# A change to a kernel

A Trainium2 kernel in Tile for eight cores. Each change is traced through the code before it is run; then its result is given, and at the end why.

## The inputs

From the reference program:

~~~python
kernel_name = 'mk_seq_postln_d1_jaxref_r4_66ff6c'
~~~

The reference program's inputs, by name, type and shape, before any split over the cores:

~~~text
L0_attn_hidden_states: bfloat16 [1, 2048, 512]
L0_attn_w_qa: bfloat16 [384, 512]
L0_attn_q_a_ln_w: bfloat16 [384]
L0_attn_w_qb: bfloat16 [3072, 384]
L0_attn_w_kva: bfloat16 [192, 512]
L0_attn_kv_a_ln_w: bfloat16 [128]
L0_attn_w_kvb: bfloat16 [4096, 128]
L0_attn_w_o: bfloat16 [512, 2048]
L0_ffn_weight: bfloat16 [512, 512]
L0_ffn_scale_weight: bfloat16 [512]
L0_ffn_bias: bfloat16 [512]
~~~

## The kernel

This version passes the check below. Lines that stand in the diff are not repeated here, as marked.

~~~python
import numpy as np
import concourse.bass as bass
from concourse import mybir
F32 = mybir.dt.float32
BF16 = mybir.dt.bfloat16
ACT = mybir.ActivationFunctionType
ALU = mybir.AluOpType
AX = mybir.AxisListType
GROUPS = [list(range(8))]
def input_shard_spec():
    return {}
def _tables():
    import ml_dtypes
    inv_freq = 1.0 / 10000.0 ** (np.arange(0, 64, 2, dtype=np.float32) / 64)
    t = np.arange(2048, dtype=np.float32)
    fr = np.outer(t, inv_freq.astype(np.float32)).astype(np.float32)
    cos, sin = np.cos(fr), np.sin(fr)
    ktab = np.concatenate([cos, sin], axis=1).reshape(8, 2, 128, 64).transpose(0, 2, 1, 3).reshape(8, 128, 128)
    qtab = np.zeros((8, 2, 128, 256), np.float32)
    for i in range(8):
        rows = np.arange(256) * 8 + i
        c, s = cos[rows].T, sin[rows].T
        qtab[i] = np.concatenate([c, c, c, c], axis=0), np.concatenate([s, s, s, s], axis=0)
    k = np.arange(128)[:, None]
    j = np.arange(16)[None, :]
    mask = np.stack([(k <= 8 * j + i) for i in range(8)]).astype(np.float32)
    cmn = np.eye(128).astype(ml_dtypes.bfloat16)
    rank = np.broadcast_to(np.arange(8, dtype=np.float32)[:, None, None], (8, 128, 16))
    percore = np.concatenate([ktab, mask, rank, qtab[:, 0], qtab[:, 1]], axis=2).astype(ml_dtypes.bfloat16)
# ... lines 30 to 36 stand in the diff
    x = ins["L0_attn_hidden_states"]
    w_qa, w_qb = ins["L0_attn_w_qa"], ins["L0_attn_w_qb"]
    w_kva, w_kvb, w_o = ins["L0_attn_w_kva"], ins["L0_attn_w_kvb"], ins["L0_attn_w_o"]
    q_ln, kv_ln = ins["L0_attn_q_a_ln_w"], ins["L0_attn_kv_a_ln_w"]
    f_w, f_s, f_b = ins["L0_ffn_weight"], ins["L0_ffn_scale_weight"], ins["L0_ffn_bias"]
    out = outs[0]
    FULL = 2048
    LMIN, LMAX = 2.0 ** -60, 2.0 ** 60
    SCALE = 192.0 ** -0.5
    with (
        tc.tile_pool(name="cst", bufs=1) as cst,
# ... lines 48 to 56 stand in the diff
        cmn = cst.tile([128, 128], BF16, name="cmn")
        ident = cmn[:]
        xq = cst.tile([128, 2, 512], BF16, name="xq")
        wqa = cst.tile([128, 3, 512], BF16, name="wqa")
        ctab = cst.tile([128, 672], BF16, name="ctab")
        kt = ctab[:, 0:128].rearrange("p (b d) -> p b d", b=2)
        mk, rank_col, qcos, qsin = ctab[:, 128:144], ctab[:, 144:145], ctab[:, 160:416], ctab[:, 416:672]
        kvln = cst.tile([128, 128], BF16, name="kvln")
        qln = cst.tile([128, 3], BF16, name="qln")
        wqbn = cst.tile([128, 16, 384], BF16, name="wqbn")
        wqbp = cst.tile([128, 8, 384], BF16, name="wqbp")
        wkb = cst.tile([128, 16, 128], BF16, name="wkb")
        wvl = cst.tile([128, 2, 128], BF16, name="wvl")
# ... lines 70 to 137 stand in the diff
                                 start=(k == 0), stop=(k == 3))
        ssk = wrk.tile([128, 2], F32, name="ssk")
        junk = wr1.tile([128, 128], F32, name="junk")
        for b in range(2):
            nc.scalar.activation(junk[:], kv[:, b, 0:128], ACT.Square, accum_out=ssk[:, b:b + 1])
        rk = wrk.tile([128, 2], F32, name="rk")
        nc.scalar.activation(rk[:], ssk[:], ACT.Ln, bias=eps6[:], scale=1.0 / 128)
        nc.scalar.activation(rk[:], rk[:], ACT.Exp, scale=-0.5)
# ... lines 146 to 189 stand in the diff
        nc.scalar.activation(rq[:], ssq[:], ACT.Ln, bias=eps6[:], scale=1.0 / 384)
# ... lines 191 to 259 stand in the diff
            rs = wrk.tile([128, 1], F32, name="bnrs")
            nc.vector.bn_stats(st[:], y)
            nc.vector.bn_aggr(mv[:], st[:])
# ... lines 263 to 407 stand in the diff
                inc = cc.remote_dma_broadcast_einops(zall[:], zo[:], remote_sem=recv, repeat="R p f -> S p R f")
                cc.wait_inc(recv, inc, acquire=[zall[:]])
            nc.sync.dma_start(
# ... lines 411 to 419 stand in the diff
~~~

## The check

Each version is built for the chip and then run in the instruction-level simulator with its race detector on. The run must end, and the outputs must be finite and agree with the reference within bounds. A version can fail by a data race, a semaphore race, a deadlock, NaN or inf, wrong values, a read of memory that it has not written, or a refusal by the build. The simulator fills memory that was never written with NaN and refuses most reads of bytes that still belong to an earlier tile. Tile gives a tile its slot at its first write; tiles of one tag take their slots in the order in which the code first writes them, while other ready work may be reordered; a deadlock over slots is found when the kernel is built. The race detector takes semaphore waits and drains, with what follows from them, as order. Queue order serves between TensorE's matmuls and transposes, except in the row-tile case below; on another engine it does not order a compute instruction's write after an earlier compute instruction's read, whatever the distance. It also counts as data races, when nothing orders them, two engines on one PSUM bank and 32-partition quadrant, reads included; two matmuls from different row tiles of one tiling mode into one bank and quadrant; and two Pool instructions in which different Q7 cores both read or both write the same 16 partitions, the cores being counted from each operand's start partition. A wait on an engine's compute instruction covers its earlier compute instructions. Most reads of SBUF or PSUM bytes last written under another tensor's name are refused, padding included.

## Change 1, to the kernel above

~~~diff
--- before.py
+++ after.py
@@ -30,7 +30,6 @@
     return cmn, percore
 def kernel(tc, ins, outs):
     nc = tc.nc
-    pid = nc.partition_id()
     cmn_np, percore_np = _tables()
     cmn_d = nc.inline_tensor(cmn_np, name="cmntab")
     percore_d = nc.inline_tensor(percore_np, name="coretab")
@@ -48,9 +47,9 @@
         tc.tile_pool(name="wrk", bufs=2) as wrk,
         tc.tile_pool(name="wr1", bufs=1) as wr1,
         tc.tile_pool(name="pp", bufs=3) as pp,
-        tc.psum_pool(name="psS", bufs=2) as psS,
-        tc.psum_pool(name="psO", bufs=1) as psO,
-        tc.psum_pool(name="psM", bufs=2) as psM,
+        tc.psum_pool(name="psS", bufs=4) as psS,
+        tc.psum_pool(name="psO", bufs=2) as psO,
+        tc.psum_pool(name="psM", bufs=1) as psM,
     ):
         xkv = cst.tile([128, 2, 512], BF16, name="xkv")
         wkva = cst.tile([128, 2, 512], BF16, name="wkva")
@@ -70,68 +69,65 @@
         wol = cst.tile([128, 4, 256], BF16, name="wol")
         fw = cst.tile([128, 4, 512], BF16, name="fw")
         fs = cst.tile([128, 4], BF16, name="fs")
-        fb = cst.tile([128, 512], BF16, name="fb")
+        fb = cst.tile([1, 512], BF16, name="fb")
         eps6 = cst.tile([128, 1], F32, name="eps6")
         eps5 = cst.tile([128, 1], F32, name="eps5")
         ones = cst.tile([128, 128], BF16, name="ones")
+        warm = cst.tile([128, 512], BF16, name="warm")
         nc.scalar.preload_act_table_set("natural_log_exp_and_others")
         nc.vector.memset(ones[:], 1.0)
+        nc.vector.memset(warm[:], 0.0)
         nc.vector.memset(eps6[:], 1e-6)
         nc.vector.memset(eps5[:], 1e-5)
+        nc.sync.dma_start(out=wkva[:, 0, :], in_=w_kva[0:128, :])
+        nc.sync.dma_start(out=wkva[0:64, 1, :], in_=w_kva[128:192, :])
+        nc.gpsimd.dma_start(out=cmn[:], in_=cmn_d[:, :])
+        nc.gpsimd.dma_start(out=kvln[:], in_=kv_ln[:].unsqueeze(0).partition_broadcast(128))
+        nc.gpsimd.dma_start(out=qln[:], in_=q_ln[:].rearrange("(j p) -> p j", p=128))
+        pid = nc.partition_id()
         xrow = x[0]
         xint = xrow.rearrange("(b p i) d -> i p b d", b=2, p=128, i=8)
         xblk = xrow.rearrange("(i b p) d -> i p b d", i=8, b=2, p=128)
         nc.sync.dma_start(out=xkv[:], in_=xblk[bass.ds(pid, 1)].squeeze(0))
-        nc.gpsimd.dma_start(out=cmn[:], in_=cmn_d[:, :])
-        nc.sync.dma_start(out=wkva[:, 0, :], in_=w_kva[0:128, :])
-        nc.sync.dma_start(out=wkva[0:64, 1, :], in_=w_kva[128:192, :])
+        nc.sync.dma_start(out=wqa[:], in_=w_qa[:, :].rearrange("(j p) d -> p j d", p=128))
         nc.sync.dma_start(out=xq[:], in_=xint[bass.ds(pid, 1)].squeeze(0))
         nc.sync.dma_start(out=ctab[:], in_=percore_d[bass.ds(pid, 1)].squeeze(0))
-        nc.gpsimd.dma_start(out=kvln[:], in_=kv_ln[:].unsqueeze(0).partition_broadcast(128))
-        nc.gpsimd.dma_start(out=qln[:], in_=q_ln[:].rearrange("(j p) -> p j", p=128))
-        nc.sync.dma_start(out=wqa[:], in_=w_qa[:, :].rearrange("(j p) d -> p j d", p=128))
         wqb3 = w_qb[:, :].rearrange("(h r) q -> r h q", r=192)
         wqbe = w_qb[:, :].rearrange("(p e r) q -> e r p q", e=2, r=192)
         wkvb3 = w_kvb[:, :].rearrange("(h r) q -> r h q", r=256)
-        for g in range(4):
-            hs = slice(4 * g, 4 * g + 4)
-            nc.sync.dma_start(out=wqbn[:, hs, :], in_=wqb3[0:128, hs, :])
-            nc.sync.dma_start(out=wkb[:, hs, :], in_=wkvb3[0:128, hs, :])
+        def load_heads(eng, lo, n):
+            hs = slice(lo, lo + n)
+            ps = slice(lo // 2, (lo + n) // 2)
+            eng.dma_start(out=wqbn[:, hs, :], in_=wqb3[0:128, hs, :])
+            eng.dma_start(out=wkb[:, hs, :], in_=wkvb3[0:128, hs, :])
             for e in range(2):
-                nc.sync.dma_start(out=wqbp[64 * e:64 * e + 64, 2 * g:2 * g + 2, :], in_=wqbe[e, 128:192, 2 * g:2 * g + 2, :])
-        nc.sync.dma_start(
-            out=wvl[:],
-            in_=w_kvb[:, :].rearrange("(i h r) q -> i r h q", i=8, h=2, r=256)[bass.ds(pid, 1)].squeeze(0)[128:256],
-        )
-        nc.sync.dma_start(
-            out=wol[:],
-            in_=w_o[:, :].rearrange("(t p) (i c) -> i p t c", p=128, i=8)[bass.ds(pid, 1)].squeeze(0),
-        )
-        nc.sync.dma_start(out=fw[:], in_=f_w[:, :].rearrange("(t p) d -> p t d", p=128))
-        nc.sync.dma_start(out=fs[:], in_=f_s[:].rearrange("(t p) -> p t", p=128))
-        nc.sync.dma_start(out=fb[:], in_=f_b[:].unsqueeze(0).partition_broadcast(128))
-        def copy(i, out, in_):
-            if i % 2:
-                nc.vector.tensor_copy(out, in_)
-            else:
-                nc.scalar.copy(out, in_)
+                eng.dma_start(out=wqbp[64 * e:64 * e + 64, ps, :], in_=wqbe[e, 128:192, ps, :])
+        load_heads(nc.sync, 0, 4)
+        load_heads(nc.sync, 4, 4)
+        wt = psS.tile([128, 512], F32, name="S")
+        for _ in range(9):
+            nc.tensor.matmul(wt[:], lhsT=ones[:], rhs=warm[:], start=True, stop=True)
         def transpose_x(src, name):
-            ps = psM.tile([128, 4, 256], BF16, name="m")
-            for b in range(2):
-                for k in range(4):
-                    nc.tensor.transpose(ps[:, k, b * 128:(b + 1) * 128], src[:, b, k * 128:(k + 1) * 128], ident)
             dst = cst.tile([128, 4, 256], BF16, name=name)
-            nc.vector.tensor_copy(dst[:, 0:2], ps[:, 0:2])
-            nc.scalar.copy(dst[:, 2:4], ps[:, 2:4])
+            for half in range(2):
+                ps = psS.tile([128, 2, 256], BF16, name="S")
+                for k in range(2):
+                    for b in range(2):
+                        c = 2 * half + k
+                        nc.tensor.transpose(ps[:, k, b * 128:(b + 1) * 128], src[:, b, c * 128:(c + 1) * 128], ident)
+                if half:
+                    nc.scalar.copy(dst[:, 2:4], ps[:])
+                else:
+                    nc.vector.tensor_copy(dst[:, 0:2], ps[:])
             return dst
-        xkvT = transpose_x(xkv, "xkvT")
         wkvaT = cst.tile([128, 4, 192], BF16, name="wkvaT")
-        ps = psM.tile([128, 4, 192], BF16, name="m")
+        ps = psO.tile([128, 4, 192], BF16, name="o")
         for k in range(4):
             nc.tensor.transpose(ps[:, k, 0:128], wkva[:, 0, k * 128:(k + 1) * 128], ident)
             nc.tensor.transpose(ps[:, k, 128:192], wkva[0:64, 1, k * 128:(k + 1) * 128], ident[0:64, 0:64])
         nc.vector.tensor_copy(wkvaT[:], ps[:])
-        kv = psM.tile([128, 2, 192], F32, name="m")
+        xkvT = transpose_x(xkv, "xkvT")
+        kv = psO.tile([128, 2, 192], F32, name="o")
         for b in range(2):
             for k in range(4):
                 nc.tensor.matmul(kv[:, b, :], lhsT=xkvT[:, k, b * 128:(b + 1) * 128], rhs=wkvaT[:, k, :],
@@ -146,44 +142,61 @@
         pay = cst.tile([128, 768], BF16, name="pay")
         payK = pay[:, 0:512].rearrange("p (a b k) -> p a b k", a=2, b=2)
         payV = pay[:, 512:768].rearrange("p (b v) -> p b v", b=2)
-        for b in range(2):
-            nc.vector.scalar_tensor_tensor(payV[:, b, :], kv[:, b, 0:128], rk[:, b:b + 1], kvln[:], ALU.mult, ALU.mult)
         t1 = wr1.tile([128, 2, 2, 32], F32, name="t1")
         t2 = wr1.tile([128, 2, 2, 32], F32, name="t2")
         kp = kv[:, :, 128:192].rearrange("p b (a d) -> p b a d", a=2)
-        kh = wr1.tile([128, 2, 128], BF16, name="kh")
-        for a in range(2):
-            nc.vector.tensor_mul(t1[:, :, a], kp[:, :, a], kt[:, :, 0:32])
-            nc.vector.tensor_mul(t2[:, :, a], kp[:, :, 1 - a], kt[:, :, 32:64])
-        nc.vector.tensor_sub(kh[:, :, 0:32], t1[:, :, 0], t2[:, :, 0])
-        nc.vector.tensor_add(kh[:, :, 32:64], t1[:, :, 1], t2[:, :, 1])
-        nc.vector.tensor_copy(kh[:, :, 64:96], kh[:, :, 32:64])
-        nc.vector.tensor_scalar_mul(kh[:, :, 96:128], kh[:, :, 0:32], -1.0)
-        ps = psM.tile([128, 2, 2, 128], BF16, name="m")
+        kh = wr1.tile([128, 2, 4, 32], BF16, name="kh")
+        nc.vector.tensor_mul(t1[:], kp, kt[:, :, 0:32].unsqueeze(2).broadcast_to([128, 2, 2, 32]))
+        nc.vector.tensor_mul(t2[:], kp, kt[:, :, 32:64].unsqueeze(2).broadcast_to([128, 2, 2, 32]))
+        nc.vector.tensor_sub(kh[:, :, 0], t1[:, :, 0], t2[:, :, 1])
+        nc.vector.tensor_add(kh[:, :, 1], t1[:, :, 1], t2[:, :, 0])
+        nc.vector.tensor_add(kh[:, :, 2], t1[:, :, 1], t2[:, :, 0])
+        nc.vector.tensor_sub(kh[:, :, 3], t2[:, :, 1], t1[:, :, 0])
+        ps = psM.tile([128, 2, 128], BF16, name="m")
         for b in range(2):
-            nc.tensor.transpose(ps[:, 0, b, :], payV[:, b, :], ident)
-            nc.tensor.transpose(ps[:, 1, b, :], kh[:, b, :], ident)
-        nc.vector.tensor_copy(payK[:], ps[:])
+            nc.tensor.transpose(ps[:, b, :], kh[:, b].rearrange("p a d -> p (a d)"), ident)
+        nc.vector.tensor_copy(payK[:, 1], ps[:])
+        ps = psM.tile([128, 2, 128], BF16, name="y")
+        for b in range(2):
+            nc.vector.scalar_tensor_tensor(payV[:, b, :], kv[:, b, 0:128], rk[:, b:b + 1], kvln[:], ALU.mult, ALU.mult)
+            nc.tensor.transpose(ps[:, b, :], payV[:, b, :], ident)
+        nc.vector.tensor_copy(payK[:, 0], ps[:])
         kvall = cst.tile([128, 8, 768], BF16, name="kvall")
         with tc.collective(replica_groups=GROUPS, shared_outs=[kvall[:]], sems=1) as cc:
             (recv,) = cc.sems
             inc = cc.remote_dma_broadcast_einops(kvall[:], pay[:], remote_sem=recv, repeat="R p f -> S p R f")
+            with tc.issue_after(cc.last_trigger.ins):
+                load_heads(nc.gpsimd, 8, 4)
+                load_heads(nc.gpsimd, 12, 4)
+                nc.gpsimd.dma_start(
+                    out=wvl[:],
+                    in_=w_kvb[:, :].rearrange("(i h r) q -> i r h q", i=8, h=2, r=256)[bass.ds(pid, 1)].squeeze(0)[128:256],
+                )
+                nc.gpsimd.dma_start(
+                    out=wol[:],
+                    in_=w_o[:, :].rearrange("(t p) (i c) -> i p t c", p=128, i=8)[bass.ds(pid, 1)].squeeze(0),
+                )
+                nc.gpsimd.dma_start(out=fs[:], in_=f_s[:].rearrange("(t p) -> p t", p=128))
+                nc.gpsimd.dma_start(out=fb[:], in_=f_b[:].unsqueeze(0))
+                nc.gpsimd.dma_start(out=fw[:], in_=f_w[:, :].rearrange("(t p) d -> p t d", p=128))
             cc.wait_inc(recv, inc, acquire=[kvall[:]])
-        xqT = transpose_x(xq, "xqT")
         wqaT = cst.tile([128, 4, 384], BF16, name="wqaT")
         for j in range(3):
-            ps = psM.tile([128, 4, 128], BF16, name="m")
+            ps = psS.tile([128, 4, 128], BF16, name="S")
             for k in range(4):
                 nc.tensor.transpose(ps[:, k, :], wqa[:, j, k * 128:(k + 1) * 128], ident)
-            copy(j, wqaT[:, :, j * 128:(j + 1) * 128], ps[:])
-        cq = psS.tile([128, 4, 256], F32, name="S")
+            (nc.vector.tensor_copy if j == 1 else nc.scalar.copy)(wqaT[:, :, j * 128:(j + 1) * 128], ps[:])
+        xqT = transpose_x(xq, "xqT")
+        sq = wr1.tile([128, 3, 256], BF16, name="sq")
+        ssq = psM.tile([128, 256], F32, name="m")
+        cqs = []
         for j in range(3):
+            cq = psS.tile([128, 256], F32, name="S")
+            cqs.append(cq)
             for k in range(4):
-                nc.tensor.matmul(cq[:, j, :], lhsT=wqaT[:, k, j * 128:(j + 1) * 128], rhs=xqT[:, k, :],
+                nc.tensor.matmul(cq[:], lhsT=wqaT[:, k, j * 128:(j + 1) * 128], rhs=xqT[:, k, :],
                                  start=(k == 0), stop=(k == 3))
-        sq = wr1.tile([128, 3, 256], BF16, name="sq")
-        nc.scalar.activation(sq[:], cq[:, 0:3, :], ACT.Square)
-        ssq = psM.tile([128, 256], F32, name="m")
+            nc.scalar.activation(sq[:, j], cq[:], ACT.Square)
         for j in range(3):
             nc.tensor.matmul(ssq[:], lhsT=ones[:], rhs=sq[:, j, :], start=(j == 0), stop=(j == 2))
         rq = wr1.tile([128, 256], F32, name="rq")
@@ -191,69 +204,221 @@
         nc.scalar.activation(rq[:], rq[:], ACT.Exp, scale=-0.5)
         cqn = cst.tile([128, 3, 256], BF16, name="cqn")
         for j in range(3):
-            nc.vector.scalar_tensor_tensor(cqn[:, j, :], cq[:, j, :], qln[:, j:j + 1], rq[:], ALU.mult, ALU.mult)
+            nc.vector.scalar_tensor_tensor(cqn[:, j, :], cqs[j][:], qln[:, j:j + 1], rq[:], ALU.mult, ALU.mult)
         wc = cst.tile([128, 3, 16, 128], BF16, name="wc")
         wp = cst.tile([128, 3, 8, 128], BF16, name="wp")
-        qn = cst.tile([128, 2, 8, 256], BF16, name="qn")
-        qp = cst.tile([128, 2, 8, 256], BF16, name="qp")
-        for g in range(4):
-            pt = psM.tile([128, 2, 3, 128], BF16, name="m")
+        qn = cst.tile([128, 16, 256], BF16, name="qn")
+        qp = cst.tile([128, 8, 2, 256], BF16, name="qp")
+        qpv = qp[:].rearrange("d p e q -> d (p e) q")
+        turn = [0]
+        def bank(shape, dt, hot):
+            turn[0] += 1
+            names = ("m", "y") if not hot else ("m", "S", "y", "S")
+            n = names[turn[0] % len(names)]
+            return (psS if n == "S" else psM).tile(shape, dt, name=n)
+        def proj_wp(g, hot):
+            pt = bank([128, 2, 3, 128], BF16, hot)
             for p in range(2):
                 for j in range(3):
                     nc.tensor.transpose(pt[:, p, j], wqbp[:, 2 * g + p, j * 128:(j + 1) * 128], ident)
             nc.vector.tensor_copy(wp[:, :, 2 * g:2 * g + 2, :].rearrange("c j p d -> c p j d"), pt[:])
-            for p in range(2):
-                ps = psS.tile([128, 2, 512], F32, name="S")
-                for e in range(2):
-                    for j in range(3):
-                        nc.tensor.matmul(ps[:, e, j * 128:(j + 1) * 128],
-                                         lhsT=wqbn[:, 4 * g + 2 * p + e, j * 128:(j + 1) * 128],
-                                         rhs=wkb[:, 4 * g + 2 * p + e, :], start=True, stop=True)
-                for e in range(2):
-                    copy(e, wc[:, :, 4 * g + 2 * p + e, :], ps[:, e, 0:384].rearrange("c (j d) -> c j d", j=3))
-            pe = psM.tile([128, 2, 256], F32, name="m")
+        def proj_wc(h, hot):
+            ps = bank([128, 3, 128], F32, hot)
+            for j in range(3):
+                nc.tensor.matmul(ps[:, j, :], lhsT=wqbn[:, h, j * 128:(j + 1) * 128], rhs=wkb[:, h, :], start=True,
+                                 stop=True)
+            (nc.vector.tensor_copy if h % 2 else nc.scalar.copy)(wc[:, :, h, :], ps[:])
+        def proj_qp(g, hot):
+            pe = bank([128, 2, 256], F32, hot)
             for p in range(2):
                 for j in range(3):
                     nc.tensor.matmul(pe[:, p], lhsT=wp[:, j, 2 * g + p, :], rhs=cqn[:, j, :], start=(j == 0),
                                      stop=(j == 2))
+            qe = wrk.tile([128, 2, 256], BF16, name="qe")
+            nc.scalar.copy(qe[:], pe[:])
             for e in range(2):
-                src = pe[64 * e:64 * e + 64]
                 for d, tab in ((0, qcos), (1, qsin)):
-                    nc.vector.tensor_mul(qp[64 * d:64 * d + 64, e, 2 * g:2 * g + 2, :], src,
+                    nc.vector.tensor_mul(qp[64 * d:64 * d + 64, 2 * g:2 * g + 2, e, :], qe[64 * e:64 * e + 64],
                                          tab[64 * e:64 * e + 64].unsqueeze(1).broadcast_to([64, 2, 256]))
-            for p in range(2):
-                pq = psM.tile([128, 2, 256], F32, name="m")
-                for e in range(2):
-                    for j in range(3):
-                        nc.tensor.matmul(pq[:, e, :], lhsT=wc[:, j, 4 * g + 2 * p + e, :], rhs=cqn[:, j, :],
-                                         start=(j == 0), stop=(j == 2))
-                nc.scalar.copy(qn[:, :, 2 * g + p, :], pq[:])
+        def proj_qn(h, hot):
+            pq = bank([128, 2, 256], F32, hot)
+            for e in range(2):
+                for j in range(3):
+                    nc.tensor.matmul(pq[:, e, :], lhsT=wc[:, j, h + e, :], rhs=cqn[:, j, :], start=(j == 0),
+                                     stop=(j == 2))
+            (nc.vector.tensor_copy if (h // 2) % 2 else nc.scalar.copy)(qn[:, h:h + 2, :], pq[:])
+        for g in range(2):
+            proj_wp(g, True)
+            for h in range(4):
+                proj_wc(4 * g + h, True)
+        for g in range(2):
+            proj_qp(g, True)
+            proj_qn(4 * g, True)
+            proj_qn(4 * g + 2, True)
         woT = wr1.tile([128, 2, 512], BF16, name="Pn")
-        for h in range(2):
-            ps = psM.tile([128, 512], BF16, name="m")
+        wovl = cst.tile([128, 2, 512], BF16, name="wovl")
+        wov = cst.tile([128, 16, 512], BF16, name="wov")
+        fwT = cst.tile([128, 4, 512], BF16, name="fwT")
+        fws = wr1.tile([128, 4, 512], BF16, name="far")
+        def wo_t(h):
+            ps = bank([128, 512], BF16, False)
             for t in range(4):
                 nc.tensor.transpose(ps[:, t * 128:(t + 1) * 128], wol[:, t, h * 128:(h + 1) * 128], ident)
-            copy(h, woT[:, h, :], ps[:])
-        wovl = cst.tile([128, 2, 512], BF16, name="wovl")
-        for h in range(2):
-            ps = psM.tile([128, 512], F32, name="m")
+            nc.vector.tensor_copy(woT[:, h, :], ps[:])
+        def wov_mm(h):
+            ps = bank([128, 512], F32, False)
             nc.tensor.matmul(ps[:], lhsT=wvl[:, h, :], rhs=woT[:, h, :], start=True, stop=True)
-            copy(h, wovl[:, h, :], ps[:])
-        wov = cst.tile([128, 8, 1024], BF16, name="wov")
-        with tc.collective(replica_groups=GROUPS, shared_outs=[wov[:]], sems=1) as cc:
-            (recv,) = cc.sems
-            inc = cc.remote_dma_broadcast_einops(wov[:], wovl[:].rearrange("p h d -> p (h d)"), remote_sem=recv,
-                                                 repeat="R p f -> S p R f")
-            cc.wait_inc(recv, inc, acquire=[wov[:]])
-        fwT = cst.tile([128, 4, 512], BF16, name="fwT")
-        fws = wr1.tile([128, 4, 512], BF16, name="far")
-        for t in range(4):
+            nc.vector.tensor_copy(wovl[:, h, :], ps[:])
+        def wov_send():
+            with tc.collective(replica_groups=GROUPS, shared_outs=[wov[:]], sems=1) as cc:
+                (recv,) = cc.sems
+                inc = cc.remote_dma_broadcast_einops(wov[:].rearrange("p (r h) d -> p r (h d)", r=8),
+                                                     wovl[:].rearrange("p h d -> p (h d)"), remote_sem=recv,
+                                                     repeat="R p f -> S p R f")
+                cc.wait_inc(recv, inc, acquire=[wov[:]])
+        def ffn_scale(t):
             nc.vector.tensor_scalar_mul(fws[:, t, :], fw[:, t, :], fs[:, t:t + 1])
-        for k in range(4):
-            ps = psM.tile([128, 512], BF16, name="m")
+        def ffn_t(k):
+            ps = bank([128, 512], BF16, False)
             for t in range(4):
                 nc.tensor.transpose(ps[:, t * 128:(t + 1) * 128], fws[:, t, k * 128:(k + 1) * 128], ident)
-            copy(k, fwT[:, k, :], ps[:])
+            nc.vector.tensor_copy(fwT[:, k, :], ps[:])
+        fill = []
+        for g in (2, 3):
+            fill.append([lambda g=g: proj_wp(g, False)])
+            for h in range(0, 4, 2):
+                fill.append([lambda h=4 * g + h: proj_wc(h, False), lambda h=4 * g + h + 1: proj_wc(h, False)])
+            fill.append([lambda g=g: proj_qp(g, False)])
+            fill.append([lambda h=4 * g: proj_qn(h, False)])
+            fill.append([lambda h=4 * g + 2: proj_qn(h, False)])
+        fill.append([lambda: wo_t(0), lambda: wo_t(1)])
+        fill.append([lambda: wov_mm(0), lambda: wov_mm(1), wov_send])
+        for t in range(4):
+            fill.append([lambda t=t: ffn_scale(t)])
+        for t in range(4):
+            fill.append([lambda t=t: ffn_t(t)])
+        groups = [(1, (0, 1)), (1, (2, 3)), (0, (0, 1)), (0, (2,)), (0, (3,))]
+        acc_t, o_t, oT_t, cnt_t, y_t, z_t = {}, {}, {}, {}, {}, {}
+        def emit_scores(u):
+            pair, quads, kb = u
+            n = len(quads)
+            q0 = max(0, 16 * (kb - 8 * pair))
+            qs = slice(128 * pair + q0, 128 * pair + 128)
+            KT = kvall[:, kb // 2, (kb % 2) * 128:(kb % 2) * 128 + 128]
+            KP = kvall[:, kb // 2, 256 + (kb % 2) * 128:256 + (kb % 2) * 128 + 128]
+            Ss = [psS.tile([128, 4, 128], F32, name="S") for _ in quads]
+            for S, qd in zip(Ss, quads):
+                nc.tensor.matmul(S[:, :, q0:], lhsT=KT, rhs=qn[:, 4 * qd:4 * qd + 4, qs], start=True, stop=False)
+            for S, qd in zip(Ss, quads):
+                nc.tensor.matmul(S[:, :, q0:], lhsT=KP, rhs=qpv[:, 4 * qd:4 * qd + 4, qs], start=False, stop=True)
+            P = pp.tile([128, n, 4, 128], BF16, name="P%d" % n)
+            for i, S in enumerate(Ss):
+                nc.scalar.activation(P[:, i, :, q0:], S[:, :, q0:], ACT.Exp, scale=SCALE)
+            if kb >= 8 * pair:
+                Pd = P[:, :, :, q0:q0 + 16].rearrange("p g h q -> p (g h) q")
+                nc.vector.tensor_mul(Pd, Pd, mk.unsqueeze(1).broadcast_to([128, 4 * n, 16]))
+            return P
+        def emit_pv(u, P):
+            pair, quads, kb = u
+            n = len(quads)
+            q0 = max(0, 16 * (kb - 8 * pair))
+            nkb = 8 * pair + 8
+            V = kvall[:, kb // 2, 512 + (kb % 2) * 128:512 + (kb % 2) * 128 + 128]
+            if kb == 0:
+                acc_t[u[:2]] = wrk.tile([128, n, 4, 128], BF16, name="acc%d" % n)
+                for qd in quads:
+                    o_t[pair, qd] = psO.tile([128, 4, 128], F32, name="o")
+            acc = acc_t[u[:2]]
+            if kb == 0:
+                nc.vector.tensor_copy(acc[:], P[:])
+            else:
+                nc.vector.tensor_add(acc[:, :, :, q0:], acc[:, :, :, q0:], P[:, :, :, q0:])
+            for i, qd in enumerate(quads):
+                nc.tensor.matmul(o_t[pair, qd][:, :, q0:], lhsT=V, rhs=P[:, i, :, q0:], start=(kb == 0),
+                                 stop=(kb == nkb - 1), skip_group_check=True)
+            if kb == nkb - 1:
+                for i, qd in enumerate(quads):
+                    finish_quad(pair, qd, acc[:, i])
+        def o_proj(pair, oT, heads, first=False, last=False, again=False):
+            if first:
+                y_t[pair] = psM.tile([128, 512], F32, name="m" if again else "y")
+                nc.tensor.matmul(y_t[pair][:], lhsT=ident, rhs=xq[:, pair, :], start=True, stop=False)
+            for h in heads:
+                nc.tensor.matmul(y_t[pair][:], lhsT=oT[:, h, :], rhs=wov[:, h, :], start=False,
+                                 stop=(last and h == heads[-1]))
+        def finish_quad(pair, qd, acc):
+            if qd == 0:
+                oT_t[pair] = wrk.tile([128, 16, 128], BF16, name="oT")
+                cnt_t[pair] = wrk.tile([1, 4], F32, name="cnt")
+            oT = oT_t[pair]
+            tail = pair == 0 and qd == 3
+            ob = o_t[pair, qd]
+            if not tail:
+                ob = wrk.tile([128, 4, 128], F32, name="ob")
+                (nc.vector.tensor_copy if qd % 2 else nc.scalar.copy)(ob[:], o_t[pair, qd][:])
+            lp = psM.tile([128, 4, 128], F32, name="m")
+            nc.tensor.matmul(lp[:], lhsT=ones[:], rhs=acc, start=True, stop=True)
+            lc = wrk.tile([128, 4, 128], F32, name="lc")
+            nc.vector.tensor_scalar(lc[:], lp[:], LMIN, LMAX, ALU.max, ALU.min)
+            ri = wrk.tile([128, 4, 128], F32, name="ri")
+            nc.scalar.activation(ri[:], lc[:], ACT.Ln)
+            nc.scalar.activation(ri[:], ri[:], ACT.Exp, scale=-1.0)
+            bad = wr1.tile([1, 4, 128], F32, name="bad")
+            nc.vector.scalar_tensor_tensor(bad[:], lp[0:1], 1.0, lc[0:1], ALU.mult, ALU.is_equal,
+                                           accum_out=cnt_t[pair][:, qd:qd + 1])
+            nc.vector.tensor_mul(oT[:, 4 * qd:4 * qd + 4, :], ob[:], ri[:])
+            if pair == 0 and qd:
+                o_proj(pair, oT, range(4 * qd - 4 if qd == 1 else 4 * qd, 4 * qd + 4), first=(qd == 1), last=(qd == 3))
+            if qd == 3:
+                if pair == 1:
+                    o_proj(pair, oT, range(16), first=True, last=True)
+                rest(pair)
+                good_f = wrk.tile([1, 1], F32, name="good_f")
+                nc.vector.reduce_sum(out=good_f[:], in_=cnt_t[pair][:], axis=AX.X)
+                good = wrk.tile([1, 1], mybir.dt.int32, name="good")
+                nc.vector.tensor_copy(good[:], good_f[:])
+                z_t[pair] = z_t[pair], good
+        def exact_attention(pair, oT):
+            nk = 1024 * (pair + 1)
+            far = wr1.tile([128, 1024], F32, name="far")
+            nc.gpsimd.iota(far[:], pattern=[[1, 1024]], base=0, channel_multiplier=-8,
+                           allow_small_or_imprecise_dtypes=True)
+            rank_f = wrk.tile([128, 1], F32, name="rank_f")
+            nc.vector.tensor_copy(rank_f[:], rank_col)
+            nc.vector.tensor_scalar(far[:], far[:], rank_f[:], -3.0e38, ALU.is_gt, ALU.mult)
+            for h in range(16):
+                qs = slice(128 * pair, 128 * pair + 128)
+                Sx = wr1.tile([128, 2048], F32, name="Sx")
+                for c in range(2 * pair + 2):
+                    S = psS.tile([128, 512], F32, name="S")
+                    r = 2 * c
+                    nc.tensor.matmul(S[:], lhsT=qn[:, h, qs], rhs=kvall[:, r:r + 2, 0:256], start=True, stop=False)
+                    nc.tensor.matmul(S[:], lhsT=qpv[:, h, qs], rhs=kvall[:, r:r + 2, 256:512], start=False, stop=True)
+                    dst = Sx[:, 512 * c:512 * c + 512]
+                    if c >= 2 * pair:
+                        nc.vector.tensor_add(dst, S[:], far[:, 512 * (c - 2 * pair):512 * (c - 2 * pair) + 512])
+                    else:
+                        nc.vector.tensor_copy(dst, S[:])
+                m = wrk.tile([128, 1], F32, name="mx")
+                nc.vector.reduce_max(out=m[:], in_=Sx[:, 0:nk], axis=AX.X)
+                nc.vector.tensor_scalar_sub(Sx[:, 0:nk], Sx[:, 0:nk], m[:])
+                l = wrk.tile([128, 1], F32, name="lx")
+                nc.scalar.activation(Sx[:, 0:nk], Sx[:, 0:nk], ACT.Exp, scale=SCALE, accum_out=l[:])
+                nc.vector.reciprocal(l[:], l[:])
+                Pn = wr1.tile([128, 2048], BF16, name="Pn")
+                nc.vector.tensor_scalar_mul(Pn[:, 0:nk], Sx[:, 0:nk], l[:])
+                o = psO.tile([128, 4, 128], F32, name="o")
+                for c in range(nk // 512):
+                    tp = psM.tile([128, 4, 128], BF16, name="m")
+                    for b in range(4):
+                        nc.tensor.transpose(tp[:, b, :], Pn[:, 512 * c + 128 * b:512 * c + 128 * b + 128], ident)
+                    PT = wrk.tile([128, 4, 128], BF16, name="PT")
+                    nc.vector.tensor_copy(PT[:], tp[:])
+                    for b in range(4):
+                        kb = 4 * c + b
+                        nc.tensor.matmul(o[:, 0, :], lhsT=kvall[:, kb // 2, 512 + (kb % 2) * 128:640 + (kb % 2) * 128],
+                                         rhs=PT[:, b, :], start=(kb == 0), stop=(kb == nk // 128 - 1))
+                nc.vector.tensor_copy(oT[:, h, :], o[:, 0, :])
         def layer_norm(y, o):
             st = wrk.tile([128, 6], F32, name="bnst")
             mv = wrk.tile([128, 2], F32, name="bnmv")
@@ -263,145 +428,30 @@
             nc.scalar.activation(rs[:], mv[:, 1:2], ACT.Ln, bias=eps5[:])
             nc.scalar.activation(rs[:], rs[:], ACT.Exp, scale=-0.5)
             nc.vector.tensor_scalar(o[:], y, mv[:, 0:1], rs[:], ALU.subtract, ALU.mult)
-        units = []
-        for pair in (1, 0):
-            for e in range(2):
-                for kb in range(8 * pair + 8):
-                    units.append((pair, e, kb))
-        acc_t, o_t, oT_t, cnt_t = {}, {}, {}, {}
-        def emit_scores(u):
-            pair, e, kb = u
-            q0 = max(0, 16 * (kb - 8 * pair))
-            qs = slice(128 * pair + q0, 128 * pair + 128)
-            KT = kvall[:, kb // 2, (kb % 2) * 128:(kb % 2) * 128 + 128]
-            KP = kvall[:, kb // 2, 256 + (kb % 2) * 128:256 + (kb % 2) * 128 + 128]
-            S = psS.tile([128, 2, 4, 128], F32, name="S")
-            for g in range(2):
-                nc.tensor.matmul(S[:, g, :, q0:], lhsT=KT, rhs=qn[:, e, 4 * g:4 * g + 4, qs], start=True, stop=False)
-            for g in range(2):
-                nc.tensor.matmul(S[:, g, :, q0:], lhsT=KP, rhs=qp[:, e, 4 * g:4 * g + 4, qs], start=False, stop=True)
-            P = pp.tile([128, 2, 4, 128], BF16, name="P")
-            nc.scalar.activation(P[:, :, :, q0:], S[:, :, :, q0:], ACT.Exp, scale=SCALE)
-            if kb >= 8 * pair:
-                Pd = P[:, :, :, q0:q0 + 16].rearrange("p g h q -> p (g h) q")
-                nc.vector.tensor_mul(Pd, Pd, mk.unsqueeze(1).broadcast_to([128, 8, 16]))
-            return P
-        def emit_pv(u, P):
-            pair, e, kb = u
-            q0 = max(0, 16 * (kb - 8 * pair))
-            nkb = 8 * pair + 8
-            V = kvall[:, kb // 2, 512 + (kb % 2) * 128:512 + (kb % 2) * 128 + 128]
-            if kb == 0:
-                acc_t[e] = wrk.tile([128, 2, 4, 128], BF16, name="acc")
-                o_t[e] = psO.tile([128, 2, 4, 128], F32, name="o")
-                nc.vector.tensor_copy(acc_t[e][:], P[:])
-            else:
-                nc.vector.tensor_add(acc_t[e][:, :, :, q0:], acc_t[e][:, :, :, q0:], P[:, :, :, q0:])
-            for g in range(2):
-                nc.tensor.matmul(o_t[e][:, g, :, q0:], lhsT=V, rhs=P[:, g, :, q0:], start=(kb == 0),
-                                 stop=(kb == nkb - 1), skip_group_check=True)
-            if kb == nkb - 1:
-                finish_group(pair, e)
-        def finish_group(pair, e):
-            if e == 0:
-                oT_t[pair] = wrk.tile([128, 2, 8, 128], BF16, name="oT")
-                cnt_t[pair] = wrk.tile([1, 4], F32, name="cnt")
-            oT = oT_t[pair]
-            ob = wrk.tile([128, 2, 4, 128], F32, name="ob")
-            nc.vector.tensor_copy(ob[:], o_t[e][:])
-            ri = wrk.tile([128, 2, 4, 128], F32, name="ri")
-            for g in range(2):
-                lp = psM.tile([128, 4, 128], F32, name="m")
-                nc.tensor.matmul(lp[:], lhsT=ones[:], rhs=acc_t[e][:, g], start=True, stop=True)
-                lc = wrk.tile([128, 4, 128], F32, name="lc")
-                nc.vector.tensor_scalar(lc[:], lp[:], LMIN, LMAX, ALU.max, ALU.min)
-                bad = wr1.tile([1, 4, 128], F32, name="bad")
-                nc.vector.scalar_tensor_tensor(bad[:], lp[0:1], 1.0, lc[0:1], ALU.mult, ALU.is_equal,
-                                               accum_out=cnt_t[pair][:, 2 * e + g:2 * e + g + 1])
-                nc.scalar.activation(ri[:, g], lc[:], ACT.Ln)
-                nc.scalar.activation(ri[:, g], ri[:, g], ACT.Exp, scale=-1.0)
-            nc.vector.tensor_mul(oT[:, e].rearrange("p (g h) q -> p g h q", g=2), ob[:], ri[:])
-            if e == 1:
-                finish_pair(pair, oT)
-        def exact_attention(pair, oT):
-            nk = 1024 * (pair + 1)
-            far = wr1.tile([128, 1024], F32, name="far")
-            nc.gpsimd.iota(far[:], pattern=[[1, 1024]], base=0, channel_multiplier=-8,
-                           allow_small_or_imprecise_dtypes=True)
-            rank_f = wrk.tile([128, 1], F32, name="rank_f")
-            nc.vector.tensor_copy(rank_f[:], rank_col)
-            nc.vector.tensor_scalar(far[:], far[:], rank_f[:], -3.0e38, ALU.is_gt, ALU.mult)
-            for h in range(16):
-                e, p = h // 8, h % 8
-                qs = slice(128 * pair, 128 * pair + 128)
-                Sx = wr1.tile([128, 2048], F32, name="Sx")
-                for half in range(pair + 1):
-                    S = psS.tile([128, 2, 512], F32, name="S")
-                    for g in range(2):
-                        r = 4 * half + 2 * g
-                        nc.tensor.matmul(S[:, g, :], lhsT=qn[:, e, p, qs], rhs=kvall[:, r:r + 2, 0:256], start=True,
-                                         stop=False)
-                        nc.tensor.matmul(S[:, g, :], lhsT=qp[:, e, p, qs], rhs=kvall[:, r:r + 2, 256:512], start=False,
-                                         stop=True)
-                    dst = Sx[:, 1024 * half:1024 * half + 1024]
-                    if half == pair:
-                        nc.vector.tensor_add(dst, S[:].rearrange("p g k -> p (g k)"), far[:])
-                    else:
-                        nc.vector.tensor_copy(dst, S[:].rearrange("p g k -> p (g k)"))
-                m = wrk.tile([128, 1], F32, name="mx")
-                nc.vector.reduce_max(out=m[:], in_=Sx[:, 0:nk], axis=AX.X)
-                nc.vector.tensor_scalar_sub(Sx[:, 0:nk], Sx[:, 0:nk], m[:])
-                l = wrk.tile([128, 1], F32, name="lx")
-                nc.scalar.activation(Sx[:, 0:nk], Sx[:, 0:nk], ACT.Exp, scale=SCALE, accum_out=l[:])
-                nc.vector.reciprocal(l[:], l[:])
-                Pn = wr1.tile([128, 2048], BF16, name="Pn")
-                nc.vector.tensor_scalar_mul(Pn[:, 0:nk], Sx[:, 0:nk], l[:])
-                o = psO.tile([128, 2, 4, 128], F32, name="o")
-                for c in range(nk // 512):
-                    tp = psM.tile([128, 4, 128], BF16, name="m")
-                    for b in range(4):
-                        nc.tensor.transpose(tp[:, b, :], Pn[:, 512 * c + 128 * b:512 * c + 128 * b + 128], ident)
-                    PT = wrk.tile([128, 4, 128], BF16, name="PT")
-                    nc.vector.tensor_copy(PT[:], tp[:])
-                    for b in range(4):
-                        kb = 4 * c + b
-                        nc.tensor.matmul(o[:, 0, 0, :], lhsT=kvall[:, kb // 2, 512 + (kb % 2) * 128:640 + (kb % 2) * 128],
-                                         rhs=PT[:, b, :], start=(kb == 0), stop=(kb == nk // 128 - 1))
-                nc.vector.tensor_copy(oT[:, e, p, :], o[:, 0, 0, :])
-        def rest(pair, oT, zo):
-            yp = psM.tile([128, 512], F32, name="m")
-            for h in range(16):
-                e, p = h // 8, h % 8
-                nc.tensor.matmul(yp[:], lhsT=oT[:, e, p, :], rhs=wov[:, p, e * 512:(e + 1) * 512],
-                                 start=(h == 0), stop=(h == 15))
-            y = wr1.tile([128, 512], F32, name="y")
-            nc.vector.tensor_add(y[:], yp[:], xq[:, pair, :])
+        def rest(pair, again=False):
+            if not again:
+                z_t[pair] = wrk.tile([128, 512], BF16, name="zo")
+            zo = z_t[pair][0] if again else z_t[pair]
+            zp = psS.tile([128, 512], F32, name="S") if again else psM.tile([128, 512], F32, name="m")
+            nc.tensor.matmul(zp[:], lhsT=ones[0:1, :], rhs=fb[:], start=True, stop=False)
             x1 = wrk.tile([128, 512], BF16, name="x1")
-            layer_norm(y[:], x1)
-            x1b = wr1.tile([128, 512], F32, name="x1b")
-            nc.vector.tensor_add(x1b[:], x1[:], fb[:])
-            ps = psM.tile([128, 4, 128], BF16, name="m")
+            layer_norm(y_t[pair][:], x1)
+            nc.tensor.matmul(zp[:], lhsT=ident, rhs=x1[:], start=False, stop=False)
+            ps = psS.tile([128, 4, 128], BF16, name="S")
             for k in range(4):
                 nc.tensor.transpose(ps[:, k, :], x1[:, k * 128:(k + 1) * 128], ident)
             x1T = wrk.tile([128, 4, 128], BF16, name="x1T")
             nc.vector.tensor_copy(x1T[:], ps[:])
-            zp = psM.tile([128, 512], F32, name="m")
             for k in range(4):
-                nc.tensor.matmul(zp[:], lhsT=x1T[:, k, :], rhs=fwT[:, k, :], start=(k == 0), stop=(k == 3))
-            z = wr1.tile([128, 512], F32, name="z")
-            nc.vector.tensor_add(z[:], zp[:], x1b[:])
-            layer_norm(z[:], zo)
-        def finish_pair(pair, oT):
-            good_f = wrk.tile([1, 1], F32, name="good_f")
-            nc.vector.reduce_sum(out=good_f[:], in_=cnt_t[pair][:], axis=AX.X)
-            good = wrk.tile([1, 1], mybir.dt.int32, name="good")
-            nc.vector.tensor_copy(good[:], good_f[:])
-            zo = wrk.tile([128, 512], BF16, name="zo")
-            rest(pair, oT, zo)
+                nc.tensor.matmul(zp[:], lhsT=x1T[:, k, :], rhs=fwT[:, k, :], start=False, stop=(k == 3))
+            layer_norm(zp[:], zo)
+        def deliver(pair):
+            zo, good = z_t[pair]
             rv = nc.values_load(good[:], min_val=0, max_val=2048)
             with tc.If(rv < FULL):
-                exact_attention(pair, oT)
-                rest(pair, oT, zo)
+                exact_attention(pair, oT_t[pair])
+                o_proj(pair, oT_t[pair], range(16), first=True, last=True, again=True)
+                rest(pair, again=True)
             zall = wr1.tile([128, 8, 512], BF16, name="zall")
             with tc.collective(replica_groups=GROUPS, shared_outs=[zall[:]], sems=1) as cc:
                 (recv,) = cc.sems
@@ -411,9 +461,18 @@
                 out=out[0].rearrange("(b p i) d -> b p i d", b=2, p=128, i=8)[pair], in_=zall[:]
             )
         prev = None
-        for u in units:
-            P = emit_scores(u)
-            if prev is not None:
-                emit_pv(*prev)
-            prev = (u, P)
+        for gi, (pair, quads) in enumerate(groups):
+            for kb in range(8 * pair + 8):
+                u = (pair, quads, kb)
+                P = emit_scores(u)
+                if prev is not None:
+                    emit_pv(*prev)
+                prev = (u, P)
+                if gi == 0 or fill:
+                    for _ in range(2 if gi == 0 and kb % 2 else 1):
+                        for f in (fill.pop(0) if fill and not (gi == 0 and kb == 0) else ()):
+                            f()
+                if gi == 3 and kb == 0:
+                    deliver(1)
         emit_pv(*prev)
+        deliver(0)
~~~

### Trace

1. The diff, hunk by hunk.
 - `pid` moves below five DMAs that do not use it.
 - PSUM pools become psS 4, psO 2, psM 1.
 - `fb` becomes `[1, 512]`, `warm` is added, loads are reordered, `load_heads` appears, and nine warm-up matmuls write `wt`.
 - `transpose_x` works in halves on tag "S"; `ps` and `kv` move to "o".
 - The `kh` rope, `payK` and `payV` are rewritten with tags "m" and "y".
 - Late weight loads move to the gpsimd queue under `issue_after`.
 - `cq` splits into three "S" tiles; `qn`, `qp` and `wov` get head-major layouts; projections become functions, partly run from `fill`.
 - Attention runs in quads over `groups`; residual and bias go through matmuls; `deliver` is separated.

2. PSUM space. Tag "S" takes 4 banks, "o" takes 2, "m" takes 1 and "y" takes 1: 8 of 8. Largest tiles: `[128, 512]` F32 is 2048 bytes, `[128, 4, 192]` BF16 is 1536, `[128, 2, 3, 128]` BF16 is 1536. Each fits one bank, so nothing spills.

3. SBUF space. `ob` and `ri` shrink from 4 KiB to 2 KiB per slot (8 KiB saved), and `y`, `x1b`, `z` go (6 KiB saved). Added: `warm` 1 KiB, `qe` 2 KiB, `P1` 3 KiB, `acc1` 2 KiB. The printed lines shrink overall.

4. Rope of k. Is the sign right now that `t2` no longer swaps halves? `t1[a] = kp[a]*cos`, `t2[a] = kp[a]*sin`. `kh0 = t1[0]-t2[1]` is kp0·cos − kp1·sin; `kh1 = t1[1]+t2[0]`; `kh2` repeats it; `kh3 = t2[1]-t1[0]` is −kh0. These equal the old four blocks. `payK[:, 1]` gets kh and `payK[:, 0]` gets payV transposed, as before, and both are written before the broadcast of `pay`.

5. Head layout. `wqbe[e, 128:192, ps]` is head 2p+e. `load_heads(lo=8, n=4)` gives `hs` 8–11 and `ps` 4–5, which matches. `qp` is `[8, 2, 256]`, flattened to 2p+e in `qpv`; `qn[:, h:h + 2]` comes from `wc[:, j, h + e]`. Both are indexed by head. Rank r sends heads 2r and 2r+1, and the view `"p (r h) d -> p r (h d)"` puts them at `wov[:, 2r + h]`, which `o_proj` reads. Consistent.

6. `proj_qp` operands: `qe[64e:64e+64]` and `tab[64e:64e+64]` start in one quadrant, so the two-input rule in the Trainium skill's VectorE page is kept; only the output starts elsewhere.

7. Does `fill` finish before its products are read? Entries: 6 for each of g = 2, 3, then 2, 4, 4: 22. In group 0, kb 0 pops none; the eight odd kb pop 16 and kb 2 to 14 pop 7, capacity 23. It is empty by kb 15. Group 1 reads heads 8–15 afterwards; `wov` and `fwT` are first read in pair 1's finish, during group 2's first trip. Lambda defaults bind g, h and t at definition.

8. Slots of "y" and "m" with one buffer each: can a holder wait for a later tile? `bank` uses of both end in group 0. `finish_quad(1, 3)` writes `lp` ("m"), then `y_t[1]` ("y"), then `zp` ("m"). `lp` is read by `lc` and `bad` alone, neither needing `zp`. `y_t[0]` is first written at `finish_quad(0, 1)`, after `rest(1)` has read `y_t[1]`. It lives through quads 2 and 3, while `lp` and `zp` use "m". In `deliver(1)` the branch uses "m" for `tp`, then for the new `y_t[1]`, and "S" for `zp`, so the live "y" is untouched. No cycle.

9. Slots of "S" and "o". Three `cq` tiles hold three of four "S" slots until `cqn`; `ssq` is on "m", so `cqn` needs no further "S". "o": group 0 holds two; `finish_quad` copies both into `ob` before group 1's `kb == 0` trip writes new ones. At `deliver(1)` quads (0,0) and (0,1) are finished and (0,2) is not yet written, so the branch has both. `acc2` has a third tile in group 2, after group 0's was read by `lp`. `oT`, `cnt`, `zo` and `good` are needed by two pairs and have two slots.

10. Partial columns. Pair 0: kb 0 has q0 = 0 and copies all of P; kb 7 has q0 = 112 and adds only `[112:]`. `P[..., :q0]` is never read. The pv matmul starts over the whole bank at kb 0. Pair 1 cuts from kb 9 on. No unwritten bytes are read.

11. Accumulation bits. `zp` starts with `ones[0:1]` against `fb` (K = 1), covering 128 partitions by 512 columns, then adds x1 and four ffn products with start=False. `y_t` starts with ident·xq and adds 16 heads: pair 0 runs 0–7, 8–11, 12–15, with stop on 15. Transposes in between land in other banks, and the Trainium skill's PSUM page limits the `first_mm` clearing to the written bank. `pe` and `pq` hold two groups per bank, but the first finishes before the second starts.

12. Does K = 1 then K = 128 in one bank break the row-tile rule? The counted conflict is between different row tiles of one tiling mode. A small tile at row 0 and the full array are not two tiles of one mode, and the full matmul uses row 0's rows too, and x1's product waits on the whole `layer_norm` chain. Closed on the printed rule.

13. Queue changes. The gpsimd loads write `wqbn`, `wkb`, `wqbp`, `wvl`, `wol`, `fs`, `fb` and `fw`, each complete over what is read; Tile orders readers. They are plain copies, legal on that queue. `issue_after` adds only NoSync edges behind the trigger, which does not depend on these loads. `wt` is written but never read.

14. Result test: each quad fills one `cnt` column, and all four precede `reduce_sum`; `z_t` becomes `(zo, good)` before `deliver` unpacks it, and the `again` path takes `[0]`. In the tail, `tensor_mul` takes one PSUM input, `ob`, and `ri` from SBUF.

15. Weighing: no fault is met. The riskiest new access is `y_t[0]` held open in the single "y" bank across `deliver(1)`; `name="m" if again else "y"` closes it. Next is the K = 1 bias matmul. The forecast is a pass.

Verdict before the run: it passes the check (chance of passing: 77 in 100).

### Result

The version passed the check.

## Why change 1 passed

A near version deadlocked:

~~~text
concourse.bass_interp.DeadlockException: Deadlock detected!
Tile y_2415 (needed by I-1273, BassTileConditionalBlock from kernel.py::450) is waiting for a slot of tag 'y' (without tag= or offset=, a tile's tag is its name) of pool 'psM' (bufs=1); all of that tag's slots are held by y_1249.
If the tiles on a line above must be live at the same time, raise bufs= for their tag or give some of them another tag.
Core 0, ins I-2465, InstRemoteDMABroadcastHostgenTriggerAnt from kernel.py::457 deadlocked waiting for instruction I-2461, InstTensorScalarPtr from kernel.py::429 to complete in instruction I-2465
[cut]
~~~

From that version to this one:

~~~diff
--- before.py
+++ after.py
@@ -340,7 +340,7 @@
                 for i, qd in enumerate(quads):
                     finish_quad(pair, qd, acc[:, i])
-        def o_proj(pair, oT, heads, first=False, last=False):
+        def o_proj(pair, oT, heads, first=False, last=False, again=False):
             if first:
-                y_t[pair] = psM.tile([128, 512], F32, name="y")
+                y_t[pair] = psM.tile([128, 512], F32, name="m" if again else "y")
                 nc.tensor.matmul(y_t[pair][:], lhsT=ident, rhs=xq[:, pair, :], start=True, stop=False)
             for h in heads:
@@ -426,5 +426,6 @@
             nc.vector.bn_stats(st[:], y)
             nc.vector.bn_aggr(mv[:], st[:])
-            nc.vector.tensor_scalar(rs[:], mv[:, 1:2], 1e-5, -0.5, ALU.add, ALU.pow)
+            nc.scalar.activation(rs[:], mv[:, 1:2], ACT.Ln, bias=eps5[:])
+            nc.scalar.activation(rs[:], rs[:], ACT.Exp, scale=-0.5)
             nc.vector.tensor_scalar(o[:], y, mv[:, 0:1], rs[:], ALU.subtract, ALU.mult)
         def rest(pair, again=False):
@@ -432,5 +433,5 @@
                 z_t[pair] = wrk.tile([128, 512], BF16, name="zo")
             zo = z_t[pair][0] if again else z_t[pair]
-            zp = psM.tile([128, 512], F32, name="m")
+            zp = psS.tile([128, 512], F32, name="S") if again else psM.tile([128, 512], F32, name="m")
             nc.tensor.matmul(zp[:], lhsT=ones[0:1, :], rhs=fb[:], start=True, stop=False)
             x1 = wrk.tile([128, 512], BF16, name="x1")
@@ -450,5 +451,5 @@
             with tc.If(rv < FULL):
                 exact_attention(pair, oT_t[pair])
-                o_proj(pair, oT_t[pair], range(16), first=True, last=True)
+                o_proj(pair, oT_t[pair], range(16), first=True, last=True, again=True)
                 rest(pair, again=True)
             zall = wr1.tile([128, 8, 512], BF16, name="zall")
~~~

The riskiest place is the pair 0 accumulator. In group 3's `kb == 0` trip, `emit_pv(*prev)` finishes quads (0, 0) and (0, 1). The latter calls `o_proj` with `first=(qd == 1)`, so `y_t[0]` takes the only "y" slot. Then `deliver(1)` emits the `tc.If(rv < FULL)` arm while `y_t[0]` still waits for quads 2 and 3 and `rest(0)`.

In the near version the arm's own `y_t[1]` was also named "y". The message says so: the conditional block I-1273 needs `y_2415`, and the one slot is held by `y_1249`, which is `y_t[0]`: tiles of one tag are first written in code order, and `y_t[0]` is the last "y" tile written before the arm. The holder is released only by work after the arm. That work needs tiles of tags "S", "m" and "o", which the arm writes first in code order, so each side waited on the other. The rule comes from the stated slot rules and the message.

`name="m" if again else "y"` puts the arm's tile on "m", which is free once `tp` has been copied. In the code `rest` first writes `zp` before `layer_norm(y_t[pair][:], x1)` reads y; `psS.tile([128, 512], F32, name="S") if again` keeps them apart. Four "S" slots also hold the arm's `ps`.

On a chip. No chip run of this version is shown, and a pass in the simulator leaves that open.

The trace in hindsight. The forecast was right, and step 8 decided it: `y_t[0]` stays live on "y" across `deliver(1)` while the arm uses "m" and "S". Step 15 named the line that the near version lacked. Step 9 has one slip: `finish_quad` for group 0 runs inside group 1's `kb == 0` trip, and the new "o" tiles are first written one trip later, when `emit_pv` gets the `kb == 0` unit; its conclusion stands. Step 12, on the K = 1 product followed by K = 128 products in `zp`, rested partly on a reading of the row-tile rule; the pass settles it for the checker only. Step 13's view that the NoSync edges of `issue_after` close no cycle is settled the same way.

To carry over. When an accumulator in a one-slot PSUM tag stays open across a conditional block, check every tile the block writes against that tag, and check that two tiles live together inside the block do not share a one-slot tag.
